# A change to a kernel

A Trainium2 kernel in Tile for eight cores. Each change is traced through the code before it is run; then its result is given, and at the end why.

## The inputs

From the reference program:

~~~python
kernel_name = 'mk_sandwich_d1_jaxref_r2_2a031b'
~~~

The reference program's inputs, by name, type and shape, before any split over the cores:

~~~text
L0_attn_x: bfloat16 [4, 2048, 512]
L0_attn_Wq: bfloat16 [512, 512]
L0_attn_bq: bfloat16 [512]
L0_attn_Wk: bfloat16 [512, 512]
L0_attn_bk: bfloat16 [512]
L0_attn_Wv: bfloat16 [512, 512]
L0_attn_bv: bfloat16 [512]
L0_attn_Wo: bfloat16 [512, 512]
L0_attn_bo: bfloat16 [512]
L0_ffn_weight: bfloat16 [512, 512]
L0_ffn_bias: bfloat16 [512]
L0_ffn_so_conv_w: bfloat16 [128, 4]
L0_ffn_so_conv_b: bfloat16 [128]
L0_ffn_so_gamma: bfloat16 [128]
L0_ffn_so_beta: bfloat16 [128]
L0_ffn_so_lin_w: bfloat16 [512, 128]
L0_ffn_so_lin_b: bfloat16 [512]
L0_ffn_si_conv_w: bfloat16 [128, 4]
L0_ffn_si_conv_b: bfloat16 [128]
L0_ffn_si_gamma: bfloat16 [128]
L0_ffn_si_beta: bfloat16 [128]
L0_ffn_si_lin_w: bfloat16 [512, 128]
L0_ffn_si_lin_b: bfloat16 [512]
~~~

## The kernel

This version passes the check below. Lines that stand in the diff are not repeated here, as marked.

~~~python
from contextlib import ExitStack
import ml_dtypes
import numpy as np
from concourse import bass, mybir
from concourse.libnrt import ArmIdentity
from concourse.kernels.custom_comms.operand import get_peer_info
F32 = mybir.dt.float32
BF = mybir.dt.bfloat16
ACT = mybir.ActivationFunctionType
ALU = mybir.AluOpType
AX = mybir.AxisListType
POOL = mybir.EngineType.Pool
# ... lines 13 to 18 stand in the diff
    peer = _PHYS[arm.logical - arm.logical % 8 + rank]
    return get_peer_info(arm.pa, peer.pa)
def input_shard_spec():
    return {"L0_attn_x": (("core_a", "core_b"), None, None)}
def kernel(tc, ins, outs):
    nc = tc.nc
    out = outs[0]
    bf16 = ml_dtypes.bfloat16
    pid = nc.sync.partition_id()
    half = pid % 2
    ident_np = np.eye(128, dtype=np.float32)
    tri = np.where(np.arange(128)[None, :] > np.arange(128)[:, None], -100.0, 0.0)
    masks_np = np.zeros((2, 128, 256), np.float32)
# ... lines 32 to 38 stand in the diff
        cp = st.enter_context(tc.tile_pool(name="const", bufs=1))
        ps = st.enter_context(tc.psum_pool(name="ps", bufs=1))
        wk = st.enter_context(tc.tile_pool(name="wk", bufs=2))
        dp = st.enter_context(tc.tile_pool(name="dp", bufs=1, space=bass.MemoryType.DRAM))
        def pe_bank(tag, bufs, dt=F32):
            return ps.tile([128, 512 if dt == F32 else 1024], dt, tag=tag, bufs=bufs, name=tag)
        E = lambda: pe_bank("e", 4)
        A = lambda: pe_bank("acc", 2)
        TP = lambda: pe_bank("tp", 2, BF)
        xin = ins["L0_attn_x"]
        xv = xin[0].rearrange("(i two p) d -> p i two d", two=2, p=128)
        xall = cp.tile([128, NT, D], BF, name="xall")
# ... lines 51 to 66 stand in the diff
                out=biases[:, 4 * i : 4 * i + 4], in_=ins[f"L0_attn_{n}"].rearrange("(c p) -> p c", p=128),
                allow_slow_non_contiguous=True,
            )
        wv_t = wload(nc.sync, "L0_attn_Wv")
        wo_t = wload(nc.sync, "L0_attn_Wo")
        bo_bc = cp.tile([128, D], BF, name="bo_bc")
        nc.sync.dma_start(out=bo_bc[:], in_=ins["L0_attn_bo"][:].partition_broadcast(128))
        wq_t = wload(nc.sync, "L0_attn_Wq")
        mask = cp.tile([128, 256], BF, name="mask")
        nc.sync.dma_start(out=mask[:], in_=masks_d[bass.ds(half, 1), :, :].rearrange("a p k -> (a p) k"))
        mhalf = cp.tile([128, 16], F32, name="mhalf")
# ... lines 78 to 85 stand in the diff
            mv = wk.tile([128, 1, 2], F32, tag="mv1", bufs=4, name="mv1")
            nc.vector.bn_stats(bs[:], src)
            nc.vector.bn_aggr(mv[:, 0, :], bs[:])
            return mv
        kO = [cp.tile([128, 4, 512], BF, name=f"kO{g}") for g in range(2)]
        kX = [cp.tile([128, 4, 512], BF, name=f"kX{g}") for g in range(2)]
        vO = [cp.tile([128, 4, D], BF, name=f"vO{g}") for g in range(2)]
        vX = [cp.tile([128, 4, D], BF, name=f"vX{g}") for g in range(2)]
        qT = [cp.tile([128, 4, 512], BF, name=f"qT{g}") for g in range(2)]
        xnT = [cp.tile([128, 4, 512], BF, tag=f"xnT{g}", name=f"xnT{g}") for g in range(2)]
        gath = [dp.tile([8, 128, D], BF, name=f"gath{j}") for j in range(NT)]
        stats = cp.tile([128, 8, 36], F32, name="stats")
        cc = st.enter_context(
            tc.collective(
                replica_groups=GROUP, sems=5 + NT,
# ... lines 101 to 108 stand in the diff
                nc.scalar.activation(dst[:, m, :], p[:], ACT.Relu, bias=bias[:, m : m + 1], scale=scl)
        def value(g, vT):
            for t in range(4):
                p = A()
                for c in range(4):
                    nc.tensor.matmul(p[:], vT[:, c, t * 128 : (t + 1) * 128], wo_t[:, c, :], start=c == 0, stop=c == 3)
                nc.vector.tensor_tensor(vO[g][:, t, :], p[:], bo_bc[:], ALU.add)
        def send(sem, dst, src):
            for arm in tc.SwitchCoreId([POOL], n=128):
                to = route(arm, (arm.logical % 8) ^ 1)
                cc.remote_dma(
# ... lines 120 to 148 stand in the diff
        full = cp.tile([128, NT, D], BF, name="full")
        stat = cp.tile([128, 2, 18], F32, name="stat")
        pts = {}
        def banks_of(j):
            n0, n1 = min(j + 1, 4), max(j - 3, 0)
            lo = [(0, 0, n0), (1, 0, n0)]
            hi = [(0, 1, n1), (1, 1, n1)]
            out_ = [lo] if n0 <= 2 else [[lo[0]], [lo[1]]]
            if n1:
                out_ += [hi] if n1 <= 2 else [[hi[0]], [hi[1]]]
            return out_
        def scores(j):
            plan = banks_of(j)
            pm = wk.tile([128, 4], F32, tag="pm", bufs=3, name="pm")
            banks = []
            for b, parts in enumerate(plan):
                e = E()
                w = 0
                for ox, g, n in parts:
                    kt = (kX if ox else kO)[g]
                    diag = 4 * g + n - 1 == j
                    for c in range(4):
                        nc.tensor.matmul(
                            e[:, w : w + n * 128], qT[j // 4][:, c, (j % 4) * 128 : (j % 4 + 1) * 128], kt[:, c, 0 : n * 128],
                            start=c == 0, stop=c == 3 and not diag,
                        )
                    w += n * 128
                    if diag:
                        nc.tensor.matmul(e[:, w - 128 : w], ident100, mask[:, ox * 128 : ox * 128 + 128], start=False, stop=True)
                nc.vector.tensor_reduce(pm[:, b : b + 1], e[:, 0:w], AX.X, ALU.max)
                banks.append((e, w))
            nb = len(plan)
            nm = wk.tile([128, 1], F32, tag="nm", bufs=3, name="nm")
            nc.vector.tensor_reduce(nm[:], pm[:, 0:nb], AX.X, ALU.max, negate=True)
            pr = wk.tile([128, 2048], BF, tag="pr", bufs=2, name="pr")
            sm = wk.tile([128, 4], F32, tag="sm", bufs=3, name="sm")
            w0 = 0
            for b, (e, w) in enumerate(banks):
                nc.scalar.activation(pr[:, w0 : w0 + w], e[:, 0:w], ACT.Exp, bias=nm[:], scale=1.0, accum_out=sm[:, b : b + 1])
                w0 += w
            rs = wk.tile([128, 1], F32, tag="rs", bufs=3, name="rs")
            nc.vector.tensor_reduce(rs[:], sm[:, 0:nb], AX.X, ALU.add)
            nc.vector.reciprocal(rs[:], rs[:])
            pts[j] = (pr, rs)
        def attend(j):
            pr, rs = pts.pop(j)
            blocks = [(ox, g, t) for parts in banks_of(j) for ox, g, n in parts for t in range(n)]
            nblk = len(blocks)
            pT = wk.tile([128, 16, 128], BF, tag="pT", bufs=2, name="pT")
            for b0 in range(0, nblk, 8):
                n = min(8, nblk - b0)
                tp = TP()
                for i in range(n):
                    nc.tensor.transpose(tp[:, i * 128 : (i + 1) * 128], pr[:, (b0 + i) * 128 : (b0 + i + 1) * 128], ident)
                src = tp[:, 0 : n * 128].rearrange("p (n k) -> p n k", k=128)
                nc.vector.tensor_copy(pT[:, b0 : b0 + n, :], src)
# ... lines 205 to 219 stand in the diff
                nc.tensor.transpose(tp[:, c * 128 : (c + 1) * 128], x2[:, j, c * 128 : (c + 1) * 128], ident)
            nc.scalar.copy(x2T[j // 4][:, :, (j % 4) * 128 : (j % 4 + 1) * 128], tp[:, 0:512].rearrange("p (c n) -> p c n", c=4))
        def conv(k, j0, j1):
            n = (j1 - j0) * 128
            at = (j0 % 4) * 128
            for b in range(2):
                p = A()
                for c in range(4):
# ... lines 228 to 243 stand in the diff
        proj(wq_t, 0, qT[0], bqs, scale)
        send(cc.sems[1], vX[0], vO[0])
        w_t = wload(nc.sync, "L0_ffn_weight")
        rows = cp.tile([1, 3, D], BF, name="rows")
        for i, n in enumerate(["L0_ffn_so_lin_b", "L0_ffn_si_lin_b", "L0_ffn_bias"]):
            nc.sync.dma_start(out=rows[:, i, :], in_=ins[n][:].unsqueeze(0))
        ones = cp.tile([1, 128], BF, name="ones")
        nc.vector.memset(ones[:], 1.0)
        small = cp.tile([128, 2, 6], BF, name="small")
        small_f = cp.tile([128, 2, 6], F32, name="small_f")
        lws = cp.tile([128, 2, 4, 128], BF, name="lws")
        band = [cp.tile([128, 4, 128], BF, name=f"band{b}") for b in range(2)]
        linT = [cp.tile([128, D], BF, name=f"linT{b}") for b in range(2)]
        for i, b in enumerate(("so", "si")):
            for at, n, name in (
                (0, 4, ins[f"L0_ffn_{b}_conv_w"].rearrange("g f -> (g f)").rearrange("(c p) -> p c", p=128)),
                (4, 1, ins[f"L0_ffn_{b}_gamma"].rearrange("(c p) -> p c", p=128)),
                (5, 1, ins[f"L0_ffn_{b}_beta"].rearrange("(c p) -> p c", p=128)),
            ):
                nc.sync.dma_start(out=small[:, i, at : at + n], in_=name, allow_slow_non_contiguous=True)
            nc.sync.dma_start(out=lws[:, i], in_=ins[f"L0_ffn_{b}_lin_w"].rearrange("(c p) g -> p c g", p=128))
        def ffn_weights():
            nc.gpsimd.tensor_copy(small_f[:], small[:])
            for i in range(2):
                nc.gpsimd.memset(band[i][:], 0.0)
                for c in range(4):
                    nc.gpsimd.tensor_scalar(band[i][:, c, 32 * c : 32 * c + 32], sel, small_f[:, i, c : c + 1], None, ALU.mult)
                tp = TP()
                for c in range(4):
                    nc.tensor.transpose(tp[:, c * 128 : (c + 1) * 128], lws[:, i, c, :], ident)
                nc.scalar.copy(linT[i][:], tp[:, 0:512])
        proj(wk_t, 1, kO[1], bk, 1.0)
        cc.wait_inc(cc.sems[0], 16, acquire=[kX[0][:]])
        cc.wait_inc(cc.sems[1], 16, acquire=[vX[0][:]])
        scores(0)
        vT1 = wk.tile([128, 4, 512], BF, tag="vT", bufs=1, name="vT1")
# ... lines 280 to 301 stand in the diff
                scores(j + 1)
            if j > 4:
                turn(j - 2)
            else:
# ... lines 306 to 331 stand in the diff
        nc.vector.tensor_tensor(sc[:], r[:], small_f[:, :, 4], ALU.mult)
# ... lines 333 to 388 stand in the diff
            dg = wk.tile([128, 128], BF, tag="dg", bufs=6, name="dg")
# ... lines 390 to 438 stand in the diff
                    gath[j][:], ob[:], remote_sem=cc.sems[5 + j], repeat="R p f -> S R p f"
                )
            else:
                nc.sync.dma_start(out=outv[j, 0, 0 : 128 * D].rearrange("(p d) -> p d", d=D), in_=ob[:])
        def ship(j):
            for arm in tc.SwitchCoreId([POOL], n=128):
                rank = arm.logical % 8
                if rank:
                    to = route(arm, 0)
                    cc.remote_dma(
                        gath[j][rank], obs[j][:], remote_sem=cc.sems[5 + j], pid=to.peer_pid,
                        routing_id=to.peer_routing_id, dma_engine_mask=to.peer_dma_mask,
                    )
        def deliver(j):
            gv = gath[j][:].rearrange("(b h) p d -> b (h p d)", h=2)
            if j < NT - 1:
                cc.wait_inc(cc.sems[5 + j], incs[j], acquire=[gath[j][:]])
                nc.sync.dma_start(out=outv[j], in_=gv, cond=is0)
                return
            for arm in tc.SwitchCoreId([POOL], n=128):
                if arm.logical % 8 == 0:
                    n = sum(
                        bin(get_peer_info(_PHYS[arm.logical + r].pa, arm.pa).peer_dma_mask).count("1") for r in range(1, 8)
                    )
                    cc.wait_inc(cc.sems[5 + j], n, acquire=[gath[j][:]])
            nc.sync.dma_start(out=outv[j, 1:4], in_=gv[1:4], cond=is0)
            nc.sync.dma_start(out=outv[j, 0:1, 128 * D :], in_=gv[0:1, 128 * D :], cond=is0)
# ... lines 466 to 555 stand in the diff
~~~

## The check

Each version is built for the chip and then run in the instruction-level simulator with its race detector on. The run must end, and the outputs must be finite and agree with the reference within bounds. A version can fail by a data race, a semaphore race, a deadlock, NaN or inf, wrong values, a read of memory that it has not written, or a refusal by the build. The simulator fills memory that was never written with NaN and refuses most reads of bytes that still belong to an earlier tile. Tile gives a tile its slot at its first write; tiles of one tag take their slots in the order in which the code first writes them, while other ready work may be reordered; a deadlock over slots is found when the kernel is built.

## Change 1, to the kernel above

~~~diff
--- before.py
+++ after.py
@@ -13,6 +13,9 @@
 GROUP = [list(range(8))]
 D = 512
 EPS = 1e-5
+STEEP = 2.0**60
+NUDGE = 2.0**-23
+DEPTH = -(2.0**50)
 NT = 8
 _PHYS = {ArmIdentity(k, n=128).logical: ArmIdentity(k, n=128) for k in range(128)}
 def route(arm, rank):
@@ -32,7 +35,7 @@
     masks_np[:, :, :128] = tri
     masks_np[0, :, 128:] = -100.0
     sel_np = (np.arange(32)[None, :] == (np.arange(128)[:, None] // 4)).astype(np.float32)
-    const_np = np.concatenate([ident_np, 100.0 * ident_np, sel_np], axis=1).astype(bf16)
+    const_np = np.concatenate([ident_np, 100.0 * ident_np, DEPTH * ident_np, sel_np], axis=1).astype(bf16)
     const_d = nc.inline_tensor(const_np)
     masks_d = nc.inline_tensor(masks_np.astype(bf16))
     with ExitStack() as st:
@@ -51,16 +54,17 @@
         for i, n in ((0, 1), (1, 1), (2, 2), (4, 2), (6, 2)):
             sl = slice(i, i + n)
             nc.sync.dma_start(out=xall[:, sl, :].unsqueeze(2), in_=xv[:, sl, bass.ds(half, 1), :])
-        const = cp.tile([128, 288], BF, name="constt")
+        const = cp.tile([128, 416], BF, name="constt")
         nc.scalar.dma_start(out=const[:], in_=const_d[:])
         ident = const[:, 0:128]
         ident100 = const[:, 128:256]
-        sel = const[:, 256:288]
+        deep = const[:, 256:384]
+        sel = const[:, 384:416]
         def wload(eng, name):
             t = cp.tile([128, 4, D], BF, tag=name, name=name)
             eng.dma_start(out=t[:], in_=ins[name].rearrange("(c p) d -> p c d", p=128))
             return t
-        wk_t = wload(nc.scalar, "L0_attn_Wk")
+        wk_t = wload(nc.sync, "L0_attn_Wk")
         biases = cp.tile([128, 12], BF, name="biases")
         for i, n in enumerate(("bk", "bv", "bq")):
             nc.sync.dma_start(
@@ -78,8 +82,7 @@
         nc.gpsimd.memset(mhalf[:], -0.5)
         def rstd_of(mv, n):
             r = wk.tile([128, n], F32, tag=f"rstd{n}", bufs=4, name="rstd")
-            nc.vector.tensor_scalar(r[:], mv[:, :, 1], EPS, None, ALU.add)
-            nc.gpsimd.tensor_tensor(r[:], r[:], mhalf[:, 0:n], ALU.pow)
+            nc.gpsimd.scalar_tensor_tensor(r[:], mv[:, :, 1], EPS, mhalf[:, 0:n], ALU.add, ALU.pow)
             return r
         def moments(src):
             bs = wk.tile([128, 6], F32, tag="bs", bufs=4, name="bs")
@@ -101,8 +104,8 @@
                 shared_outs=[t[:] for t in (*kX, *vX, stats, *gath)],
             )
         )
-        def proj(wt, g, dst, bias, scl):
-            for m in range(4):
+        def proj(wt, g, dst, bias, scl, ms=range(4)):
+            for m in ms:
                 p = E()
                 for c in range(4):
                     nc.tensor.matmul(p[:], wt[:, c, m * 128 : (m + 1) * 128], xnT[g][:, c, :], start=c == 0, stop=c == 3)
@@ -120,29 +123,54 @@
                     dst[:], src[:], remote_sem=sem, pid=to.peer_pid, routing_id=to.peer_routing_id,
                     dma_engine_mask=to.peer_dma_mask,
                 )
+        xst = cp.tile([128, NT, 9], F32, name="xst")
+        def stats_of(s):
+            nc.vector.bn_stats(xst[:, s, 0:6], xall[:, s, :])
+        def aggr_of(s):
+            nc.vector.bn_aggr(xst[:, s, 6:8], xst[:, s, 0:6])
+        def rstd_in(s, n=1):
+            nc.gpsimd.scalar_tensor_tensor(xst[:, s : s + n, 8], xst[:, s : s + n, 7], EPS, mhalf[:, 0:n], ALU.add, ALU.pow)
+        xns = {}
         def normalize(s):
-            st8 = wk.tile([128, 10], F32, tag="ln0", bufs=3, name="st8")
-            nc.vector.bn_stats(st8[:, 0:6], xall[:, s, :])
-            nc.vector.bn_aggr(st8[:, 6:8], st8[:, 0:6])
-            nc.vector.tensor_scalar(st8[:, 8:9], st8[:, 7:8], EPS, None, ALU.add)
-            nc.gpsimd.tensor_tensor(st8[:, 9:10], st8[:, 8:9], mhalf[:, 0:1], ALU.pow)
-            xn = wk.tile([128, D], BF, tag="xn", bufs=4, name="xn")
-            nc.vector.tensor_scalar(xn[:], xall[:, s, :], st8[:, 6:7], st8[:, 9:10], ALU.subtract, ALU.mult)
-            tp = TP()
+            xns[s] = wk.tile([128, D], BF, tag="xn", bufs=4, name="xn")
+            nc.vector.tensor_scalar(xns[s][:], xall[:, s, :], xst[:, s, 6:7], xst[:, s, 8:9], ALU.subtract, ALU.mult)
+        def flip(s):
+            xn, tp = xns.pop(s), TP()
             for c in range(4):
                 nc.tensor.transpose(tp[:, c * 128 : (c + 1) * 128], xn[:, c * 128 : (c + 1) * 128], ident)
             nc.scalar.copy(
                 xnT[s // 4][:, :, (s % 4) * 128 : (s % 4 + 1) * 128], tp[:, 0:512].rearrange("p (c n) -> p c n", c=4)
             )
-        with tc.high_priority():
-            for s in range(4):
-                normalize(s)
+        start = tc.manual_schedule(
+            engines={nc.vector.engine, nc.gpsimd.engine, nc.tensor.engine, nc.scalar.engine}
+        )
+        start.__enter__()
+        spin = pe_bank("tp", 2)
+        for _ in range(9):
+            nc.tensor.matmul(spin[:, 0:416], ident, const[:], start=True, stop=True)
+        stats_of(0)
+        stats_of(1)
+        aggr_of(0)
+        rstd_in(0)
+        stats_of(2)
+        aggr_of(1)
+        rstd_in(1)
+        stats_of(3)
+        aggr_of(2)
+        normalize(0)
+        flip(0)
+        aggr_of(3)
+        rstd_in(2, 2)
+        normalize(1)
+        flip(1)
+        normalize(2)
+        flip(2)
+        normalize(3)
+        flip(3)
         bias_f = cp.tile([128, 12], F32, name="bias_f")
         scale = 1.0 / float(np.sqrt(np.float32(D)))
         nc.gpsimd.tensor_copy(bias_f[:, 0:8], biases[:, 0:8])
         nc.gpsimd.tensor_scalar(bias_f[:, 8:12], biases[:, 8:12], scale, None, ALU.mult)
-        for s in range(4, NT):
-            normalize(s)
         bk, bv, bqs = bias_f[:, 0:4], bias_f[:, 4:8], bias_f[:, 8:12]
         x1 = cp.tile([128, NT, D], F32, name="x1")
         x2 = cp.tile([128, NT, D], BF, name="x2")
@@ -205,15 +233,43 @@
             y = A()
             for b, (ox, g, t) in enumerate(blocks):
                 nc.tensor.matmul(y[:], pT[:, b, :], (vX if ox else vO)[g][:, t, :], start=b == 0, stop=b == nblk - 1)
+            return y, rs
+        def settle(j, y, rs):
             o = wk.tile([128, D], F32, tag="o", bufs=2, name="o")
             nc.scalar.activation(o[:], y[:], ACT.Relu, scale=rs[:])
             mv = moments(o[:])
             r = rstd_of(mv, 1)
             nc.vector.tensor_scalar(o[:], o[:], mv[:, 0, 0:1], r[:], ALU.subtract, ALU.mult)
-            (nc.vector if j == NT - 1 else nc.gpsimd).tensor_tensor(x1[:, j, :], o[:], xall[:, j, :], ALU.add)
+            nc.gpsimd.tensor_tensor(x1[:, j, :], o[:], xall[:, j, :], ALU.add)
             mv2 = moments(x1[:, j, :])
             r2 = rstd_of(mv2, 1)
             nc.vector.tensor_scalar(x2[:, j, :], x1[:, j, :], mv2[:, 0, 0:1], r2[:], ALU.subtract, ALU.mult)
+        def settle_last(j, y, rs, between):
+            o = wk.tile([128, D], F32, tag="o", bufs=2, name="o")
+            nc.scalar.activation(o[:], y[:], ACT.Relu, scale=rs[:])
+            mv = wk.tile([128, 2], F32, tag="mvl", bufs=1, name="mvl")
+            bs = wk.tile([128, 6], F32, tag="bs", bufs=4, name="bs")
+            tn = wk.tile([128, 8], F32, tag="tn", bufs=1, name="tn")
+            mx, vx = xst[:, j, 6:7], xst[:, j, 7:8]
+            nc.vector.bn_stats(bs[:], o[:])
+            prod = wk.tile([128, D], BF, tag="prod", bufs=1, name="prod")
+            nc.vector.bn_aggr(mv[:], bs[:])
+            r = rstd_of(mv[:].unsqueeze(1), 1)
+            nc.vector.tensor_tensor_reduce(prod[:], o[:], xall[:, j, :], 2.0 / D, 0.0, ALU.mult, ALU.add, tn[:, 0:1])
+            nc.vector.tensor_scalar(tn[:, 1:2], mv[:, 0:1], mx, 2.0, ALU.mult, ALU.mult)
+            nc.vector.tensor_scalar(tn[:, 4:5], vx, EPS, None, ALU.add)
+            nc.vector.tensor_tensor(tn[:, 2:3], tn[:, 0:1], tn[:, 1:2], ALU.subtract)
+            nc.vector.scalar_tensor_tensor(tn[:, 3:4], mv[:, 1:2], r[:], tn[:, 2:3], ALU.mult, ALU.add)
+            nc.vector.tensor_tensor(tn[:, 6:7], mv[:, 0:1], r[:], ALU.mult)
+            nc.vector.scalar_tensor_tensor(tn[:, 5:6], tn[:, 3:4], r[:], tn[:, 4:5], ALU.mult, ALU.add)
+            r2 = wk.tile([128, 1], F32, tag="rstd1", bufs=4, name="r2")
+            nc.gpsimd.tensor_tensor(r2[:], tn[:, 5:6], mhalf[:, 0:1], ALU.pow)
+            nc.vector.tensor_tensor(tn[:, 7:8], tn[:, 6:7], mx, ALU.add)
+            x1r = wk.tile([128, D], F32, tag="x1r", bufs=1, name="x1r")
+            nc.vector.scalar_tensor_tensor(x1r[:], o[:], r[:], xall[:, j, :], ALU.mult, ALU.add)
+            between()
+            nc.vector.tensor_scalar(x2[:, j, :], x1r[:], tn[:, 7:8], r2[:], ALU.subtract, ALU.mult)
+            nc.gpsimd.tensor_scalar(x1[:, j, :], x1r[:], tn[:, 6:7], None, ALU.subtract)
         def turn(j):
             tp = TP()
             for c in range(4):
@@ -228,16 +284,32 @@
                     nc.tensor.matmul(p[:, 0:n], band[b][:, c, :], x2T[j0 // 4][:, c, at : at + n], start=c == 0, stop=c == 3)
                 nc.vector.bn_stats(stat[:, b, k * 6 : k * 6 + 6], p[:, 0:n])
                 nc.scalar.copy(xc[b][:, j0 * 128 : j1 * 128], p[:, 0:n])
-        def dense(j, on_act):
+        def dense(j, on_act, parts=2):
             p = A()
-            for c in range(4):
-                nc.tensor.matmul(p[:], x2T[j // 4][:, c, (j % 4) * 128 : (j % 4 + 1) * 128], w_t[:, c, :], start=c == 0, stop=c == 3)
-            if on_act:
-                nc.scalar.copy(full[:, j, :], p[:])
-            else:
-                nc.vector.tensor_copy(full[:, j, :], p[:])
+            def mm(cs):
+                for c in cs:
+                    nc.tensor.matmul(
+                        p[:], x2T[j // 4][:, c, (j % 4) * 128 : (j % 4 + 1) * 128], w_t[:, c, :], start=c == 0, stop=c == 3
+                    )
+            def finish():
+                mm((2, 3))
+                if on_act:
+                    nc.scalar.copy(full[:, j, :], p[:])
+                else:
+                    nc.vector.tensor_copy(full[:, j, :], p[:])
+            mm((0, 1))
+            if parts == 2:
+                finish()
+            return finish
         vT = [wk.tile([128, 4, 512], BF, tag="vT", bufs=1, name="vT") for g in range(1)]
-        proj(wk_t, 0, kO[0], bk, 1.0)
+        for m in range(4):
+            proj(wk_t, 0, kO[0], bk, 1.0, (m,))
+            stats_of(4 + m)
+            aggr_of(4 + m)
+            rstd_in(4 + m)
+            normalize(4 + m)
+            flip(4 + m)
+        start.__exit__(None, None, None)
         proj(wv_t, 0, vT[0], bv, 1.0)
         send(cc.sems[0], kX[0], kO[0])
         value(0, vT[0])
@@ -280,22 +352,22 @@
         proj(wv_t, 1, vT1, bv, 1.0)
         send(cc.sems[2], kX[1], kO[1])
         scores(1)
-        attend(0)
+        settle(0, *attend(0))
         value(1, vT1)
         send(cc.sems[3], vX[1], vO[1])
         scores(2)
-        attend(1)
+        settle(1, *attend(1))
         proj(wq_t, 1, qT[1], bqs, scale)
         x2T = [cp.tile([128, 4, 512], BF, tag=f"xnT{g}", name=f"x2T{g}") for g in range(2)]
         xc = [cp.tile([128, 1024], F32, tag=("L0_attn_Wv", "L0_attn_Wq")[b], name=f"xc{b}") for b in range(2)]
         scores(3)
-        attend(2)
+        settle(2, *attend(2))
         cc.wait_inc(cc.sems[2], 16, acquire=[kX[1][:]])
         cc.wait_inc(cc.sems[3], 16, acquire=[vX[1][:]])
         ffn_weights()
         turn(0)
         scores(4)
-        attend(3)
+        settle(3, *attend(3))
         turn(1)
         for j in range(4, NT):
             if j + 1 < NT:
@@ -306,26 +378,35 @@
                 turn(2)
             if j == 5:
                 conv(0, 0, 4)
-            attend(j)
-        turn(6)
-        conv(1, 4, 7)
+            last = attend(j)
+            if j < NT - 1:
+                settle(j, *last)
         fixed = tc.manual_schedule(engines={nc.vector.engine, nc.scalar.engine, nc.gpsimd.engine, nc.tensor.engine, nc.sync.engine})
         fixed.__enter__()
+        def between():
+            dense(0, True)
+            turn(6)
+            dense(1, True)
+            conv(1, 4, 7)
+        settle_last(NT - 1, *last, between)
         turn(7)
+        rest2 = dense(2, True, 1)
         conv(2, 7, 8)
+        rest2()
         inc = cc.remote_dma_broadcast_einops(
             stats[:], stat[:].rearrange("p b s -> p (b s)"), remote_sem=cc.sems[4], repeat="R p f -> S p R f"
         )
         cc.wait_inc(cc.sems[4], inc, acquire=[stats[:]])
         warm = wk.tile([128, 1], F32, tag="warm", bufs=1, name="warm")
         nc.scalar.activation(warm[:], stat[:, 1, 17:18], ACT.Gelu)
-        for j in range(3):
+        for j in range(3, 6):
             dense(j, True)
         mvs = wk.tile([128, 2, 2], F32, tag="mvs", bufs=1, name="mvs")
+        flat = wk.tile([128, 2, 144], F32, tag="flat", bufs=1, name="flat")
         for b in range(2):
-            flat = wk.tile([128, 144], F32, tag="flat", name="flat")
-            nc.vector.tensor_copy(flat[:].rearrange("p (r s) -> p r s", s=18), stats[:, :, b * 18 : b * 18 + 18])
-            nc.vector.bn_aggr(mvs[:, b, :], flat[:])
+            nc.vector.tensor_copy(flat[:, b, :].rearrange("p (r s) -> p r s", s=18), stats[:, :, b * 18 : b * 18 + 18])
+        for b in range(2):
+            nc.vector.bn_aggr(mvs[:, b, :], flat[:, b, :])
         r = rstd_of(mvs, 2)
         sc = wk.tile([128, 2], F32, tag="sc", bufs=1, name="sc")
         bi = wk.tile([128, 2], F32, tag="bi", bufs=1, name="bi")
@@ -333,56 +414,71 @@
         nc.vector.tensor_tensor(bi[:], mvs[:, :, 0], sc[:], ALU.mult)
         nc.vector.tensor_tensor(bi[:], small_f[:, :, 5], bi[:], ALU.subtract)
         xaT = [cp.tile([128, 1024], BF, name=f"xa{b}") for b in range(2)]
-        def activate(hf, b):
-            cols = slice(hf * 512, (hf + 1) * 512)
+        def activate(cols, b):
             nc.scalar.activation(xaT[b][:, cols], xc[b][:, cols], ACT.Gelu, bias=bi[:, b : b + 1], scale=sc[:, b : b + 1])
-        for hf in range(2):
-            for b in range(2):
-                activate(hf, b)
+        dense(6, False)
+        for cols in (slice(0, 256), slice(256, 1024)):
+            for b in (1, 0):
+                activate(cols, b)
         outv = out.rearrange("b (j r) d -> j b (r d)", r=256)
         is0 = pid == 0
         units, tiles, obs, incs = {}, {}, {}, {}
+        def of(u):
+            return u // 2, 1 - u % 2
         def logits(u):
-            j, b = u // 2, u % 2
+            j, b = of(u)
             lp = E()
             nc.tensor.matmul(lp[:], xaT[b][:, j * 128 : (j + 1) * 128], linT[b][:], start=True, stop=False)
             nc.tensor.matmul(lp[:], ones[:], rows[:, b, :], start=False, stop=True)
-            units[u] = lp
-        def peak(u):
-            lp = units[u]
-            m8 = wk.tile([128, 8], F32, tag="m8", bufs=10, name="m8")
-            nc.vector.max(m8[:], lp[:])
-            units[u] = dict(lp=lp, left=lp, m8=m8)
-        def begin(u, whole):
-            unit = units[u]
-            lp, m8 = unit["lp"], unit["m8"]
-            nm = wk.tile([128, 1], F32, tag="fnm", bufs=6, name="fnm")
-            nc.vector.tensor_scalar(nm[:], m8[:, 0:1], -1.0, None, ALU.mult)
-            if whole:
-                e8 = wk.tile([128, 8], F32, tag="m8", bufs=10, name="e8")
-                nc.scalar.activation(e8[:], m8[:], ACT.Exp, bias=nm[:])
-            e = wk.tile([128, D], F32, tag="ex", bufs=6, name="ex")
-            sm = wk.tile([128, 1], F32, tag="fsm", bufs=6, name="fsm")
-            nc.scalar.activation(e[:], lp[:], ACT.Exp, bias=nm[:], accum_out=sm[:])
-            unit.update(e=e, sm=sm, nm=nm)
-            if whole:
-                unit.update(left=e, m8=e8)
-        def replace(u):
-            unit = units[u]
-            left = wk.tile([128, D], F32, tag="left", bufs=6, name="left")
-            nc.vector.match_replace(left[:], unit["m8"][:], unit["left"][:], -1.0 if u else -3.0e38)
-            unit["left"] = left
+            units[u] = dict(lp=lp, left=lp)
         def largest(u):
             m8 = wk.tile([128, 8], F32, tag="m8", bufs=10, name="m8")
             nc.vector.max(m8[:], units[u]["left"][:])
             units[u]["m8"] = m8
+        def negate(u):
+            nm = wk.tile([128, 1], F32, tag="fnm", bufs=6, name="fnm")
+            nc.vector.tensor_scalar(nm[:], units[u]["m8"][:, 0:1], -1.0, None, ALU.mult)
+            units[u]["nm"] = nm
+        def begin(u):
+            unit = units[u]
+            e = wk.tile([128, D], F32, tag="ex", bufs=6, name="ex")
+            sm = wk.tile([128, 1], F32, tag="fsm", bufs=6, name="fsm")
+            nc.scalar.activation(e[:], unit["lp"][:], ACT.Exp, bias=unit["nm"][:], accum_out=sm[:])
+            unit.update(e=e, sm=sm)
+        def cut_a(u):
+            cut = wk.tile([128, 2], F32, tag="cut", bufs=6, name="cut")
+            nc.vector.tensor_scalar(cut[:, 0:1], units[u]["m8"][:, 7:8], -STEEP * (1.0 - NUDGE), 2.0**20, ALU.mult, ALU.add)
+            units[u]["cut"] = cut
+        def cut_b(u):
+            cut = units[u]["cut"]
+            nc.vector.scalar_tensor_tensor(
+                cut[:, 1:2], units[u]["m8"][:, 7:8], -STEEP * (1.0 + NUDGE), cut[:, 0:1], ALU.mult, ALU.max
+            )
+        def mark(u):
+            sg = wk.tile([128, D], BF, tag="sg", bufs=6, name="mk")
+            nc.scalar.activation(sg[:], units[u]["lp"][:], ACT.Relu, bias=units[u]["cut"][:, 1:2], scale=STEEP)
+            units[u]["mark"] = sg
+        def knock(u):
+            j, b = of(u)
+            left = pe_bank("tp", 2)
+            nc.tensor.matmul(left[:], xaT[b][:, j * 128 : (j + 1) * 128], linT[b][:], start=True, stop=False)
+            nc.tensor.matmul(left[:], ones[:], rows[:, b, :], start=False, stop=False)
+            nc.tensor.matmul(left[:], deep, units[u]["mark"][:], start=False, stop=True)
+            units[u]["left"] = left
+        def replace(u):
+            unit = units[u]
+            left = wk.tile([128, D], F32, tag="left", bufs=6, name="left")
+            nc.vector.match_replace(left[:], unit["m8"][:], unit["left"][:], -3.0e38)
+            unit["left"] = left
         def strip(u):
             unit = units[u]
-            sg = wk.tile([128, D], BF, tag="sg", bufs=4, name="sg")
-            nc.scalar.activation(sg[:], unit["left"][:], ACT.Sign, bias=unit["m8"][:, 7:8], scale=-1.0)
+            soft = wk.tile([128, 1], F32, tag="soft", bufs=4, name="soft")
+            nc.scalar.activation(soft[:], unit["m8"][:, 7:8], ACT.Exp, bias=unit["nm"][:])
+            sg = wk.tile([128, D], BF, tag="sg", bufs=6, name="sg")
+            nc.scalar.activation(sg[:], unit["e"][:], ACT.Sign, bias=soft[:], scale=-1.0)
             rest = wk.tile([128, D], F32, tag="left", bufs=6, name="rest")
-            nc.gpsimd.tensor_tensor(rest[:], unit["left"][:], sg[:], ALU.mult)
-            unit["left"] = rest
+            nc.gpsimd.tensor_tensor(rest[:], unit["e"][:], sg[:], ALU.mult)
+            unit.update(left=rest, soft=True)
         def weigh(u):
             rc = wk.tile([128, 1], F32, tag="rc", bufs=3, name="rc")
             nc.vector.reciprocal(rc[:], units[u]["sm"][:])
@@ -390,49 +486,67 @@
             nc.scalar.activation(dg[:], ident, ACT.Copy, scale=rc[:])
             units[u]["dg"] = dg
         def gate(u):
-            j, b = u // 2, u % 2
+            j, b = of(u)
             exg = wk.tile([128, D], BF, tag="exg", bufs=4, name="exg")
             nc.gpsimd.tensor_tensor(exg[:], units[u]["e"][:], (x2 if b else full)[:, j, :], ALU.mult)
             units[u]["exg"] = exg
-        def close(u):
+        def close(u, src="e"):
             unit = units[u]
-            if u < 1:
-                top = wk.tile([128, 8], F32, tag="m8", bufs=10, name="top")
-                nc.scalar.activation(top[:], unit["m8"][:], ACT.Exp, bias=unit["nm"][:])
-                unit["m8"] = top
+            thr = unit["m8"]
+            if src == "e" and "soft" not in unit:
+                thr = wk.tile([128, 8], F32, tag="m8", bufs=10, name="thr")
+                nc.scalar.activation(thr[:], unit["m8"][:], ACT.Exp, bias=unit["nm"][:])
             gk = wk.tile([128, D], BF, tag="gk", bufs=5, name="gk")
-            nc.vector.scalar_tensor_tensor(gk[:], unit["e"][:], unit["m8"][:, 7:8], unit["exg"][:], ALU.is_ge, ALU.mult)
+            nc.vector.scalar_tensor_tensor(gk[:], unit[src][:], thr[:, 7:8], unit["exg"][:], ALU.is_ge, ALU.mult)
             units[u] = gk, unit["dg"]
         def sparse(j):
-            gi, dgi = units[2 * j + 1]
-            tp = pe_bank("tp", 2)
+            gi, dgi = units[2 * j]
+            tp = E()
             for c in range(4):
                 nc.tensor.matmul(tp[:, c * 128 : (c + 1) * 128], gi[:, c * 128 : (c + 1) * 128], dgi[:], start=True, stop=True)
             xsT = wk.tile([128, D], BF, tag="xsT", bufs=2, name="xsT")
             nc.scalar.copy(xsT[:], tp[:])
-            units[2 * j + 1] = xsT
+            units[2 * j] = xsT
         def combine(j):
-            (go, dgo), xsT = units.pop(2 * j), units.pop(2 * j + 1)
+            xsT = units.pop(2 * j)
             o = A()
             nc.tensor.matmul(o[:], ones[:], rows[:, 2, :], start=True, stop=False)
-            nc.tensor.matmul(o[:], dgo[:], go[:], start=False, stop=False)
             for c in range(4):
-                nc.tensor.matmul(o[:], xsT[:, c * 128 : (c + 1) * 128], w_t[:, c, :], start=False, stop=c == 3)
+                nc.tensor.matmul(o[:], xsT[:, c * 128 : (c + 1) * 128], w_t[:, c, :], start=False, stop=False)
             tiles[j] = o
+        def complete(j):
+            go, dgo = units.pop(2 * j + 1)
+            nc.tensor.matmul(tiles[j][:], dgo[:], go[:], start=False, stop=True)
         def norm(j):
-            mv = moments(tiles[j][:])
-            tiles[j] = tiles[j], mv, rstd_of(mv, 1)
-        def scale_out(j):
+            bs = wk.tile([128, 6], F32, tag="bs", bufs=4, name="bs")
+            nc.vector.bn_stats(bs[:], tiles[j][:])
+            tiles[j] = tiles[j], bs
+        def norm_more(j):
+            o, bs = tiles[j]
+            mv = wk.tile([128, 1, 2], F32, tag="mv1", bufs=4, name="mv1")
+            nc.vector.bn_aggr(mv[:, 0, :], bs[:])
+            tiles[j] = o, mv, rstd_of(mv, 1)
+        def shift(j):
             o, mv, r = tiles[j]
             nb = wk.tile([128, 1], F32, tag="nb", bufs=3, name="nb")
             nc.vector.scalar_tensor_tensor(nb[:], mv[:, 0, 0:1], -1.0, r[:], ALU.mult, ALU.mult)
+            tiles[j] = o, mv, r, nb
+        def scale_out(j, last=False):
+            o, mv, r, nb = tiles[j]
             y = wk.tile([128, D], F32, tag="o", bufs=2, name="y")
-            nc.scalar.activation(y[:], o[:], ACT.Identity, bias=nb[:], scale=r[:])
+            n = D // 2 if last else D
+            nc.scalar.activation(y[:, 0:n], o[:, 0:n], ACT.Identity, bias=nb[:], scale=r[:])
+            if last:
+                nc.vector.tensor_scalar(y[:, n:], o[:, n:], mv[:, 0, 0:1], r[:], ALU.subtract, ALU.mult)
             tiles[j] = y
-        def residual(j):
+        def residual(j, eng):
             ob = wk.tile([128, D], BF, tag="ob", bufs=4, name="ob")
-            eng = nc.vector if j >= NT - 2 else nc.gpsimd
-            eng.tensor_tensor(ob[:], tiles.pop(j)[:], x1[:, j, :], ALU.add)
+            y, n = tiles.pop(j), D // 2
+            if j == NT - 1:
+                for sl in (slice(n, D), slice(0, n)):
+                    eng.tensor_tensor(ob[:, sl], y[:, sl], x1[:, j, sl], ALU.add)
+            else:
+                eng.tensor_tensor(ob[:], y[:], x1[:, j, :], ALU.add)
             obs[j] = ob
             if j < NT - 1:
                 incs[j] = cc.remote_dma_broadcast_einops(
@@ -466,90 +580,93 @@
         nu = 2 * NT
         logits(0)
         logits(1)
+        dense(7, False)
         logits(2)
-        peak(0)
+        largest(0)
+        negate(0)
         replace(0)
-        begin(0, False)
-        peak(1)
-        begin(1, True)
+        largest(1)
+        cut_a(1)
+        negate(1)
+        cut_b(1)
+        mark(1)
+        knock(1)
         largest(0)
+        begin(0)
+        begin(1)
         replace(0)
-        peak(2)
-        begin(2, True)
+        gate(0)
         largest(0)
+        weigh(0)
         replace(0)
-        weigh(0)
-        gate(0)
-        replace(1)
-        largest(0)
-        largest(1)
-        strip(1)
-        weigh(1)
-        close(0)
-        logits(3)
-        for t in range(3, nu):
-            j = (t - 4) // 2
-            if t > 3:
-                largest(t - 3)
-            if t > 5 and t % 2 == 0:
-                scale_out(j - 1)
-            if t > 3:
-                close(t - 3)
-            largest(t - 2)
-            gate(t - 2)
-            if t > 6 and t % 2:
-                residual(j - 1)
-                if j > 1:
-                    deliver(j - 2)
-            strip(t - 2)
-            if t % 2 == 0:
-                sparse(j)
-            replace(t - 1)
-            weigh(t - 1)
-            if t > 4 and t % 2:
-                norm(j)
-            largest(t - 1)
-            if t % 2 == 0:
-                combine(j)
-            strip(t - 1)
-            peak(t)
-            begin(t, True)
+        for t in range(2, nu):
+            a, b, c, odd, j = t, t - 1, t - 2, t % 2, t // 2
+            if odd:
+                sparse(j - 1)
             if t + 1 < nu:
                 logits(t + 1)
-            if t % 2 == 0 and t // 2 + 1 < NT:
-                dense(t // 2 + 1, True)
-        a, b, c, j = nu - 3, nu - 2, nu - 1, NT - 1
+            if not odd and t > 5:
+                scale_out(j - 3)
+                residual(j - 3, nc.gpsimd)
+                if j > 3:
+                    deliver(j - 4)
+            gate(b)
+            largest(b)
+            largest(a)
+            cut_a(b)
+            negate(a)
+            cut_b(b)
+            cut_a(a)
+            mark(b)
+            knock(b)
+            if odd:
+                combine(j - 1)
+            largest(c)
+            cut_b(a)
+            mark(a)
+            knock(a)
+            begin(a)
+            if not odd and t > 3:
+                norm(j - 2)
+            largest(b)
+            if not odd and t > 3:
+                norm_more(j - 2)
+            strip(b)
+            close(c)
+            if odd:
+                complete(j - 1)
+            weigh(b)
+            if odd and t > 4:
+                shift(j - 2)
+        b, c, j = nu - 1, nu - 2, NT - 1
         gate(b)
-        gate(c)
-        largest(a)
         scale_out(j - 2)
+        residual(j - 2, nc.gpsimd)
         deliver(j - 3)
         largest(b)
-        close(a)
-        residual(j - 2)
-        sparse(j - 1)
-        weigh(c)
-        replace(c)
+        norm(j - 1)
         replace(b)
-        combine(j - 1)
+        norm_more(j - 1)
+        weigh(b)
         largest(c)
         largest(b)
-        replace(c)
-        close(b)
-        largest(c)
-        norm(j - 1)
-        replace(c)
-        scale_out(j - 1)
-        largest(c)
         close(c)
         sparse(j)
-        residual(j - 1)
+        combine(j)
+        replace(b)
+        shift(j - 1)
+        scale_out(j - 1)
+        largest(b)
+        close(b, "lp")
+        complete(j)
+        residual(j - 1, nc.vector)
         deliver(j - 2)
-        combine(j)
         norm(j)
-        scale_out(j)
+        norm_more(j)
+        shift(j)
+        scale_out(j, True)
         deliver(j - 1)
-        residual(j)
+        residual(j, nc.vector)
         fixed.__exit__(None, None, None)
         ship(NT - 1)
         deliver(NT - 1)
~~~

### Trace

1. The hunks in order.
 - Constants: STEEP, NUDGE, DEPTH. const grows 288 to 416 columns. Wk load moves to the sync queue.
 - rstd_of becomes one gpsimd instruction. proj takes ms.
 - normalize is split into stats_of/aggr_of/rstd_in/normalize/flip over a new xst [128,8,9]. A `start` manual schedule with a spin tile of tag tp.
 - attend returns y, rs. New settle and settle_last (mvl, tn, prod, x1r).
 - dense can be split (tag acc). between() runs inside settle_last. flat is one tile.
 - Unit order becomes `of(u) = u//2, 1-u%2`. knock/mark/cut replace some match_replace. sparse moves from tp to e. The tail loop is rewritten, and the last scale_out/residual are split in halves.

2. Constants. Widths 128+128+128+32 = 416, matching `const[:, 384:416]`. -(2^50) is exact in bf16. spin writes `spin[:, 0:416]`, 1664 bytes, inside one 2 KiB bank. Each matmul has start=True and const comes from a DMA that Tile orders. Closed.

3. Is xst written before each read? aggr_of(s) writes 6:8 from 0:6, and rstd_in writes column 8 from column 7. Vector order: stats 0, 1, aggr 0, stats 2, aggr 1, stats 3, aggr 2, normalize(0), aggr 3, normalize(1..3). rstd_in(0) needs only aggr 0. rstd_in(2,2) follows aggr 3 and its shapes are [128,2]. For s=4..7 each trip runs stats, aggr, rstd, normalize, flip. tp slots: spin, flip0; flip1 takes spin's slot after PE finishes; flip2 needs flip0's scalar copy, earlier in order. bk is sliced from bias_f before the m loop. Closed by `bk, bv, bqs = bias_f[...]`.

4. gpsimd scalar_tensor_tensor: SBUF operands only, so PSUM is not touched. The Trainium skill does not say that this instruction is absent on GpSimd; ADD and POW ran there or on Vector separately. This stays a small builder risk.

5. SBUF space, since buffers grow. Large const-pool tiles: xall 8192, const 832, five weights 20480, twelve k/v/q/xnT tiles 49152, stats 1152, x1 16384, x2 8192, full 8192, xa 4096, rows 3072, lws 2048, band+linT 4096, bo_bc 1024, mask 512: 127424. Work pool: pr 8192, pT 8192, o 4096, xn 4096, vT 4096, left 12288, ex 12288, sg 6144, exg 4096, gk 5120, dg 1536, xsT 2048, ob 4096, prod 1024, x1r 2048, flat 1152: 80512. Small const tiles at 32-byte granules: about 960. Small work tags: about 2304. Total about 211200. The Trainium skill's SBUF page gives about 208 KiB = 212992. It fits by about 1.8 KB. PSUM is 4+2+2 = 8 banks.

6. settle_last arithmetic. tn0 = 2·mean(o·x), tn1 = 2·mo·mx, tn2 = 2cov, tn3 = var·r + 2cov, tn5 = tn3·r + vx + EPS. That is var(x1)+EPS. x1r = o·r + x has mean tn6 + mx = tn7, and x1 = x1r − tn6. Correct. The accumulation goes to an F32 column tn[:,0:1], only prod is bf16. rstd1 has 4 slots, r and r2 use two.

7. Does the split dense(2) deadlock on acc with 2 slots? `rest2 = dense(2, True, 1)` holds one. conv(2,7,8) allocates p for b=0 and again for b=1 before rest2() on the PE. The b=1 tile needs the b=0 slot, whose readers (`bn_stats`, `nc.scalar.copy`) come next on Vector and Scalar. Slots come from a free pool, so the first freed one serves. A strict rotation would hang; nothing states one. In between(), y(7) is read by the first scalar activation and dense(0) takes the other slot; dense(1) and conv follow freed ones. conv(1,4,7) needs turns 4, 5, 6: turn(4) at j=6, turn(5) at j=7, turn(6) in between(). Closed.

8. Top-32 count. Unit 0: largest, replace, three times, then largest(c) at t=2: four eights = 32. Unit 1: largest and knock before the loop; at t=2 largest (16), knock, largest (24), strip; at t=3 largest(c) gives 32. Unit 15: largest+knock at t=15, then largest, replace, largest, replace, largest: 32, closed on "lp" with a logit threshold. No eight is lost.

9. Are marks sound and finite? For t8>0 the cut is −2^60·t8(1−2^-23)+2^20, so an element equal to t8 gives at least 2^20. For t8 below about −2^-18 the max picks the (1+2^-23) product, for 0 it gives 2^20. Marks of 2^60·diff, diff about 2^4, times 2^50 give about 2^114, under the fp32 limit. Unmarked entries get 0·finite = 0, so knocked logits keep the bits of lp, because the same two matmuls run in the same order. strip then has soft equal to e at the threshold, Sign 0. `units[u]["mark"]` is always written before knock. Closed.

10. tp slots in the loop. At t: left1(b) is read by largest(b), freed; knock(b) takes one, knock(a) the other; left2(b) is read by the second largest(b). Two live at most. At t=3 the left2(1) slot was freed by t=2's largest. After the loop left1(15) is read by largest and replace. Closed.

11. e slots. t=2: lp 1, 2, 3. t=3: lp1 was last read by mark(1) at t=2, so lp 2, 3, sparse(0), lp 4 make four. t=4: 3, 4, 5. t=15: 14, 15, sparse(6). unit 15's lp survives to close with sparse(7): two. acc: combine(0) t=3, combine(1) t=5, scale_out(0) t=6, combine(2) t=7: two. combine(7) comes after scale_out(5). Closed.

12. Coverage. gate 0, 1..14, 15; weigh 0, 1..14, 15; close 0..13, 14, 15; sparse/combine 0..6, 7; complete 0..6, 7 each after its close; norm 0..5, 6, 7; shift 0..5, 6, 7 before scale_out; residual 0..4, 5, 6, 7; deliver 0..3, 4, 5, 6, then 7. `x2 if b else full` matches the swapped unit order, and full[:,7] comes from dense(7) before the loop. Other rings: ex holds 3 of 6, exg and gk under their bufs, m8 short-lived.

13. Last tile: scalar reads o[:,0:256], Vector o[:,256:512] of one bank. The PSUM page makes simultaneous reads by two engines a collision, but Tile serializes same-bank accesses of two engines within a tensor. y halves are disjoint; residual reads each after its writer. Each deliver before the last waits on sends that all cores issue earlier in the same order, and deliver(7) waits on rank 0 alone for the ship(7) sends of the other ranks, so no cross-core cycle appears.

14. Weighing: no certain fault was found. Residual risks are the SBUF margin, gpsimd scalar_tensor_tensor and tensor_tensor_reduce at the build, and the acc slot of step 7. The riskiest new access is conv's second acc tile while dense(2) is open, closed by conv's own `nc.scalar.copy(xc[b]...)` freeing the slot. The forecast is a pass.

Verdict before the run: it passes the check (chance of passing: 72 in 100).

### Result

The version was refused by the build.

~~~text
ValueError: I-175: Engine Pool is invalid for TensorScalarPtr instruction. Must be DVE. A scalar_tensor_tensor runs only on the Vector engine (DVE), and the compiler refuses the program. Use nc.vector.scalar_tensor_tensor
~~~

## Trying a fix

The message I-175 refuses a scalar_tensor_tensor issued on Pool: the instruction, named TensorScalarPtr there, runs only on DVE. Change 1 issues it on `nc.gpsimd` in two places, `rstd_of` and `rstd_in`, each folding `ALU.add` of EPS and `ALU.pow` with `mhalf` into one instruction. Step 4 of the trace saw a small builder risk there but let both stand. Every other printed scalar_tensor_tensor is on `nc.vector`. A repair that keeps this work on Pool has to form the same (variance + EPS) ** -0.5 from instructions that Pool takes, at both places. The kernel before the change already ran `nc.gpsimd.tensor_tensor` with `ALU.pow`, and `nc.gpsimd.tensor_scalar` with an immediate for `bias_f`. Two Pool instructions in that form keep the work off Vector, as the change intends, and put no `ALU.pow` on Vector, where no printed line has one.

~~~diff
--- before.py
+++ after.py
@@ -83,5 +83,6 @@
         def rstd_of(mv, n):
             r = wk.tile([128, n], F32, tag=f"rstd{n}", bufs=4, name="rstd")
-            nc.gpsimd.scalar_tensor_tensor(r[:], mv[:, :, 1], EPS, mhalf[:, 0:n], ALU.add, ALU.pow)
+            nc.gpsimd.tensor_scalar(r[:], mv[:, :, 1], EPS, None, ALU.add)
+            nc.gpsimd.tensor_tensor(r[:], r[:], mhalf[:, 0:n], ALU.pow)
             return r
         def moments(src):
@@ -130,5 +131,6 @@
             nc.vector.bn_aggr(xst[:, s, 6:8], xst[:, s, 0:6])
         def rstd_in(s, n=1):
-            nc.gpsimd.scalar_tensor_tensor(xst[:, s : s + n, 8], xst[:, s : s + n, 7], EPS, mhalf[:, 0:n], ALU.add, ALU.pow)
+            nc.gpsimd.tensor_scalar(xst[:, s : s + n, 8], xst[:, s : s + n, 7], EPS, None, ALU.add)
+            nc.gpsimd.tensor_tensor(xst[:, s : s + n, 8], xst[:, s : s + n, 8], mhalf[:, 0:n], ALU.pow)
         xns = {}
         def normalize(s):
~~~

Both refused instructions are gone, and each replacement writes the sum before the in-place power reads it, on one engine and the same partitions. No tile, slot or byte is added, and the Vector order is unchanged. What remains is what the refusal may have hidden: `tensor_tensor_reduce` at the build, the SBUF margin of about 1.8 KB, the second acc tile of conv while dense(2) is open, and the Top-32 marks. None of them shows a certain fault, so a pass is more likely. Chance of passing: 71 in 100.

The patched version passed the check.

The run confirms the cause: with both refused instructions replaced the version passed, though it was not run on a chip. The patch cures the fault for the check, adds no semaphore or order between engines and keeps the rest of the change. It gives up only the fusion, at one more Pool instruction per call. Both hunks ran together. No other printed place issues a `scalar_tensor_tensor` on Pool.

## Why change 1 failed

The rule that decides the case comes from the message: the build takes a `scalar_tensor_tensor` on the Vector engine alone. Before the change these lines were protected by the split: `nc.vector.tensor_scalar` added EPS, and `nc.gpsimd.tensor_tensor` raised the sum to the power.

On a chip. The build refuses this version, so no program exists and nothing reaches a chip.

The trace in hindsight. Step 4 was the wrong step. It reached the right instruction and then wrote "ADD and POW ran there or on Vector separately", calling it "a small builder risk". Legality of the two operations was taken for legality of the fused instruction.

The printed code gave a warning. The removed lines of `rstd_of` and `normalize` split add and pow over two engines, and every other printed `scalar_tensor_tensor` (in `settle_last`, `cut_b`, `close` and `shift`) is on `nc.vector`; only the two new ones are on `nc.gpsimd`. That pattern proves no rule, but it made the engine change the first suspect.

Step 14 listed this place among the residual risks and still forecast a pass. Step 7 rests on an assumption about slot choice rather than a printed line; the patched version keeps those `dense` and `conv` lines, and its run met no deadlock there.

To carry over. When a change fuses two instructions into one `scalar_tensor_tensor`, check that the fused instruction itself is allowed on the engine named, not only its two ALU operations: the build refuses it on Pool.
